# A change to a kernel

A Trainium2 kernel in raw Bass. Each change is traced through the code before it is run; then its result is given, and at the end why.

## The inputs

From the reference program:

~~~python
kernel_name = 'mk_flamingo_gated_d1_seqx_r2_c07e27'
~~~

The reference program's inputs, by name, type and shape:

~~~text
x: float32 [32, 100, 512]
ctx_1024: float32 [32, 722, 512]
g_xattn: float32 [1]
g_ffn: float32 [1]
L0_xattn_wq: float32 [512, 512]
L0_xattn_bq: float32 [512]
L0_xattn_wk: float32 [512, 512]
L0_xattn_bk: float32 [512]
L0_xattn_wv: float32 [512, 512]
L0_xattn_bv: float32 [512]
L0_xattn_wo: float32 [512, 512]
L0_xattn_bo: float32 [512]
L0_ffn_g_info: float32 [12, 2, 512]
L0_ffn_W_qkv: float32 [512, 1536]
L0_ffn_W_proj: float32 [512, 512]
L0_ffn_b_proj: float32 [512]
~~~

## The kernel

This version passes the check below. Parts that the changes do not touch are left out, as marked.

~~~python
from contextlib import ExitStack
import numpy as np
import concourse.bass as bass
from concourse import mybir
F32 = mybir.dt.float32
F32R = mybir.dt.float32r
ALU = mybir.AluOpType
ACT = mybir.ActivationFunctionType
AX = mybir.AxisListType
P = 128
B, S, D = 32, 100, 512
C = 722
H, HD = 16, 32
KT = D // P
HPT = P // HD
REG = 5
ROWS = B * S
EPS = 1e-5
LOGIT_SCALE = HD ** -0.5
THRESHOLD = 0.9
MASKED = 2.0 ** 100
class Tally:
    def __init__(self, sem, base=0):
        self.sem, self.base, self.n = sem, base, 0
# ... lines 25 to 27 left out
    def wait(self, engine, back=0):
        engine.wait_ge(self.sem, self.base + (self.n - back))
class Memory:
    def __init__(self, nc, ctx, prefix):
        self.nc, self.ctx, self.prefix = nc, ctx, prefix
    def sb(self, name, shape, dt=F32):
        return self.ctx.enter_context(self.nc.sbuf_tensor(self.prefix + name, shape, dt))
    def ps(self, name, shape):
        return self.ctx.enter_context(self.nc.psum_tensor(self.prefix + name, shape, F32))
    def sem(self, name):
        return self.ctx.enter_context(self.nc.semaphore(self.prefix + name))
def f32(ap):
    return ap.bitcast(F32)
def repeated(ap, dim, times):
    shape = list(ap.shape)
    shape[dim] = times
    return ap.broadcast_to(shape)
def row_of(vector, partitions):
    return repeated(vector.rearrange("(a n) -> a n", a=1), 0, partitions)
def three_products(pe, out, left_hi, left_lo, right_hi, right_lo, first, last):
    pe.matmul(out, left_hi, right_hi, start=first, stop=False)
    pe.matmul(out, left_hi, right_lo, start=False, stop=False)
    return pe.matmul(out, left_lo, right_hi, start=False, stop=last)
class Shared:
# ... lines 52 to 66 stand in the diff
GB = 4
GROUPS = B // GB
GS = GB * S
def stage_queries(nc, shared, x, wq, bq, ident_dram, q_parts, context, wk, wv):
    with ExitStack() as ctx:
        m = Memory(nc, ctx, "q_")
        ident = shared.ident
        w_raw = m.sb("w_raw", [P, KT, D])
        w_hi, w_lo = m.sb("w_hi", [P, KT, D], F32R), m.sb("w_lo", [P, KT, D], F32R)
        bias = m.sb("bias", [P, KT])
        eps = m.sb("eps", [P, 1])
        rows = m.sb("rows", [S, GB, D])
        stats, moments = m.sb("stats", [S, GB, 6]), m.sb("moments", [S, GB, 2])
        std, rstd = m.sb("std", [S, GB]), m.sb("rstd", [S, GB])
        normed = m.sb("normed", [S, GB, D])
# ... lines 82 to 85 left out
        bank = [m.ps(f"bank{i}", [P, 512]) for i in range(8)]
        turned, product = bank[:4], bank[4:]
        loaded, w_split, rows_in = m.sem("loaded"), m.sem("w_split"), m.sem("rows_in")
# ... lines 89 to 97 left out
        def all_groups(engine, body):
            body(0, 0)
            with engine.Fori(0, (GROUPS - 4) // 2) as u:
# ... lines 101 to 105 left out
        def _(sp):
            sp.dma_start(rows[:], x_groups[0]).then_inc(rows_in, 16)
            sp.dma_start(w_raw[:], wq.rearrange("(k p) n -> p k n", p=P)).then_inc(loaded, 16)
            sp.dma_start(bias[:], bq.rearrange("(k p) -> p k", p=P), allow_slow_non_contiguous=True).then_inc(loaded, 16)
            sp.dma_start(ident[:], ident_dram).then_inc(shared.ident_in, 16)
            def load(g):
                sp.wait_ge(normed_ready, g)
                sp.dma_start(rows[:], x_groups[g]).then_inc(rows_in, 16)
            def store(g, odd):
                sp.wait_ge(q_hi_ready, g * KT + KT)
                sp.wait_ge(q_lo_ready, g * KT + KT)
                for part, tile in enumerate((q_hi[odd], q_lo[odd])):
                    dst = q_parts[part].rearrange("(k p) n -> p k n", p=P)
                    sp.dma_start(dst[:, :, bass.ds(g * GS, GS)], f32(tile[:])).then_inc(stored[odd], 16)
            def body(g, odd, *at_the_end):
                if not at_the_end:
# ... lines 122 to 128 stand in the diff
            for odd in range(2):
                sp.wait_ge(stored[odd], 16 * GROUPS)
        @block.vector
        def _(dve):
            dve.memset(eps[:], EPS).then_inc(eps_set, 1)
            STEPS = GB + GB + 1
            def normalise(g, follows=True):
                step = Tally(dve_step, g * STEPS)
                dve.wait_ge(rows_in, g * 16 + 16)
                for r in range(GB):
                    step.done(dve.bn_stats(stats[:, r, :], rows[:, r, :]))
                step.wait(dve)
# ... lines 141 to 148 left out
                for r in range(GB):
                    last = dve.tensor_scalar(normed[:, r, :], rows[:, r, :], moments[:, r, 0:1],
                                             rstd[:, r:r + 1], ALU.subtract, ALU.mult)
                last.then_inc(normed_ready, 1)
            def split_rows(g, odd):
                for k in range(KT):
                    dve.wait_ge(xt_hi_ready, g * KT + k + 1)
                    dve.tensor_tensor(xt_lo[odd][:, k, :], turned[k][:, 0:GS], xt_hi[odd][:, k, :],
                                      ALU.subtract).then_inc(xt_lo_ready, 1)
            def split_queries(g, odd):
                for k in range(KT):
                    dve.wait_ge(q_hi_ready, g * KT + k + 1)
                    dve.scalar_tensor_tensor(q_lo[odd][:, k, :], product[k][:, 0:GS], bias[:, k:k + 1],
                                             q_hi[odd][:, k, :], ALU.add, ALU.subtract).then_inc(q_lo_ready, 1)
# ... lines 163 to 171 left out
            dve.tensor_tensor(w_lo[:], w_raw[:], w_hi[:], ALU.subtract).then_inc(w_split, 1)
# ... lines 173 to 176 left out
        def _(act):
# ... lines 178 to 181 left out
            def split_rows(g, odd):
                for k in range(KT):
                    act.wait_ge(turned_ready, g * KT + k + 1)
                    act.activation(xt_hi[odd][:, k, :], turned[k][:, 0:GS], ACT.Copy).then_inc(xt_hi_ready, 1)
# ... lines 186 to 200 left out
            act.activation(w_hi[:], w_raw[:], ACT.Copy).then_inc(w_split, 1)
# ... lines 202 to 205 left out
        def _(pe):
            pe.wait_ge(shared.ident_in, 16)
            def turn(g):
                pe.wait_ge(normed_ready, g + 1)
                for k in range(KT):
                    for r in range(GB):
                        last = pe.transpose(turned[k][:, r * S:(r + 1) * S],
                                            normed[:, r, k * P:(k + 1) * P], ident[0:S, 0:S])
                    last.then_inc(turned_ready, 1)
            def project(g, odd, follows):
                pe.wait_ge(xt_lo_ready, g * KT + KT)
                for n in range(KT):
                    if follows:
                        pe.wait_ge(q_lo_ready, (g - 1) * KT + n + 1)
                    for k in range(KT):
                        cols = slice(n * P, (n + 1) * P)
                        last = three_products(pe, product[n][:, 0:GS], w_hi[:, k, cols], w_lo[:, k, cols],
                                              xt_hi[odd][:, k, :], xt_lo[odd][:, k, :], k == 0, k == KT - 1)
                    last.then_inc(product_ready, 1)
            def body(g, odd, more_turns=True, more_rows=True):
                if more_turns:
                    pe.wait_ge(xt_lo_ready, g * KT + KT)
                    turn(g + 1)
                project(g, odd, not (isinstance(g, int) and g == 0))
            turn(0)
# ... lines 231 to 237 stand in the diff
MAX_HALVES = (slice(0, HALF), slice(C - HALF, C))
STACK = 3 * HD
SROWS = STACK + HPT
VW = 2 * HD + 2
HG = 2
PR = 4
V_PARTS, K_PARTS = 4, 2
V_HELD = 4
PARTS = {"values": V_PARTS, "keys": K_PARTS}
def front_plan():
    plan, peaks = [], 0
    parts = [(t, p) for t in range(CT) for p in range(V_PARTS)]
    spread = len(parts) - V_HELD
    for n, (t, p) in enumerate(parts[:spread]):
        plan.append(("values", t, p))
        while peaks < H and peaks * spread < n * H:
            plan.append(("peak", peaks, 0))
            peaks += 1
            if peaks % HPT == 2 and peaks > HPT:
                plan.append(("shift", peaks // HPT - 1, 0))
# ... lines 258 to 266 stand in the diff
        if 0 < h < H:
            plan.append(("scores", h, 0))
        if with_next:
            at = sum(WORK_AFTER[:h])
            plan += FIRST_WORK[at:at + WORK_AFTER[h]]
        if h == 1:
            plan.append(("shift", KT - 1, 0))
# ... lines 274 to 291 stand in the diff
        key_bias = m.sb("key_bias", [P, KT])
# ... lines 293 to 299 stand in the diff
        prob = [m.sb(f"prob{i}", [P, CT, S]) for i in range(2)]
        parted = [m.sb(f"parted{i}", [P, CT, 2, S], F32R) for i in range(PR)]
        mixed = m.sb("mixed", [VW, H, S])
        work = [m.ps(f"work{i}", [P, 512]) for i in range(2)]
        pair = [m.ps(f"pair{i}", [P, 2, 512]) for i in range(2)]
# ... lines 305 to 311 stand in the diff
        peak_full, peak_done = m.sem("peak_full"), m.sem("peak_done")
        shift_full, shift_done = m.sem("shift_full"), m.sem("shift_done")
        scores_full, exp_hi_done, exp_done = m.sem("scores_full"), m.sem("exp_hi_done"), m.sem("exp_done")
        p_lo_done, mix_done = m.sem("p_lo_done"), m.sem("mix_done")
        mixed_done, stored = m.sem("mixed_done"), m.sem("stored")
        block = ctx.enter_context(nc.Block())
        def c_rows(t):
            return P if t < CT - 1 else C_LAST
        def stack_queries(engine, b, half):
            heads = slice(half * H // 2, (half + 1) * H // 2)
            for n, part in enumerate((0, 0, 1)):
                src = q_parts[part].rearrange("(h d) n -> d h n", d=HD)[:, heads, bass.ds(b * S, S)]
                engine.dma_start(f32(q_stack[n * HD:(n + 1) * HD, heads, :]), src).then_inc(q_in[half], 16)
        @block.sync
        def _(sp):
            sp.dma_start(neg_ident[:], neg_ident_dram).then_inc(consts_in, 16)
            sp.dma_start(key_bias[:], bk.rearrange("(k p) -> p k", p=P), allow_slow_non_contiguous=True).then_inc(consts_in, 16)
            def stack_keys(n):
                for j in range(HPT):
                    for place, part in enumerate((k_hi, k_lo, k_hi)):
                        sp.dma_start(f32(k_stack[place * HD:(place + 1) * HD, n * HPT + j, 0:C]),
                                     f32(part[n % 2][j * HD:(j + 1) * HD, :])).then_inc(k_in[n], 16)
            def store_mix(b):
                sp.wait_ge(mixed_done, (b + 1) * (H // HG))
                for n in range(2):
                    dst = mix_parts[n].rearrange("(h d) n -> d h n", d=HD)[:, :, bass.ds(b * S, S)]
# ... lines 338 to 352 stand in the diff
                    stack_keys(n)
                store_mix(b)
            shared.load_weights(sp, next_weights)
            store_mix(B - 1)
# ... lines 357 to 365 stand in the diff
                pool.memset(f32(part), value).then_inc(cleared, 1)
        @block.scalar
        def _(act):
            def split_weights(n, hi):
                act.wait_ge(w_in[n], 16)
                act.activation(hi[:], raw_w[n][:], ACT.Copy).then_inc(w_hi_done, 1)
            split_weights(0, wk_hi)
            act.wait_ge(consts_in, 32)
# ... lines 374 to 380 stand in the diff
                    if kind == "values":
# ... lines 382 to 391 stand in the diff
                            before = (n + 2) % KT
                            times = 0 if b is None else b + 1
                            act.wait_ge(k_in[before], (times + (1 if n >= 2 else 0)) * 16 * 3 * HPT)
                        cols = HALVES[half]
                        ins = act.activation(k_hi[n % 2][:, cols], bank[:, 0:cols.stop - cols.start],
                                             ACT.Identity, bias=key_bias[:, n:n + 1])
                    ins.then_inc(work_hi, 1)
                elif kind == "scores":
                    act.wait_ge(scores_full, b * H + i + 1)
                    logits = pair[i % 2][:, :, 0:CT // 2 * S].rearrange("p a (t s) -> p a t s", s=S)
                    if i >= PR:
                        act.wait_ge(mix_done, b * H + i - PR + 1)
                    act.activation(parted[i % PR][:, :, 0, :].rearrange("p (a t) s -> p a t s", a=2), logits,
                                   ACT.Exp).then_inc(exp_hi_done, 1)
                    if i >= 2:
                        act.wait_ge(p_lo_done, b * H + i - 1)
                    act.activation(prob[i % 2][:, :, :].rearrange("p (a t) s -> p a t s", a=2), logits,
                                   ACT.Exp).then_inc(exp_done, 1)
                    if with_next and i % (H // 2) == H // 2 - 1:
                        stack_queries(act, b + 1, i // (H // 2))
            for kind, i, part in FIRST_WORK:
# ... lines 413 to 419 stand in the diff
            for kind, i, part in batch_plan(False):
                emit(kind, i, part, B - 1)
        @block.vector
        def _(dve):
# ... lines 424 to 435 stand in the diff
                    if kind == "values":
                        r = c_rows(i)
# ... lines 438 to 449 stand in the diff
                        ins = dve.scalar_tensor_tensor(k_lo[n % 2][:, cols], bank[:, 0:cols.stop - cols.start],
                                                       key_bias[:, n:n + 1], k_hi[n % 2][:, cols],
                                                       ALU.add, ALU.subtract)
                    ins.then_inc(work_lo, 1)
                elif kind == "peak":
                    dve.wait_ge(peak_full, b * H + i + 1)
                    dve.tensor_reduce(peak[:, i:i + 1], pair[i % 2][0:S, :, 0:HALF], AX.XY, ALU.max
                                      ).then_inc(peak_done, 1)
                elif kind == "shift":
                    dve.wait_ge(shift_full, b * KT + i + 1)
                    dve.tensor_tensor(q_stack[STACK:SROWS, i * HPT:(i + 1) * HPT, :],
                                      repeated(shift_bank[0:HPT, :].unsqueeze(1), 1, HPT),
                                      repeated(neg_ident[:].unsqueeze(2), 2, S), ALU.mult
                                      ).then_inc(shift_done, 1)
                elif kind == "scores":
                    dve.wait_ge(exp_done, b * H + i + 1)
                    if i >= PR:
                        dve.wait_ge(mix_done, b * H + i - PR + 1)
                    p = parted[i % PR]
                    dve.tensor_tensor(p[:, :, 1, :], prob[i % 2][:], p[:, :, 0, :], ALU.subtract
                                      ).then_inc(p_lo_done, 1)
                elif kind == "mix" and i % HG == HG - 1:
                    g = i // HG
                    dve.wait_ge(mix_done, b * H + i + 1)
                    if g == 0 and stored_before:
                        dve.wait_ge(stored, b * 48)
                    dve.tensor_reduce(mixed[:, g * HG:(g + 1) * HG, :],
                                      mix[g % 2][0:VW, 0:HG * 2 * S].rearrange("p (h a s) -> p h s a", a=2, s=S),
                                      AX.X, ALU.add).then_inc(mixed_done, 1)
            for kind, i, part in FIRST_WORK:
# ... lines 480 to 486 stand in the diff
                for kind, i, part in batch_plan(True):
                    emit(kind, i, part, b)
            for kind, i, part in batch_plan(False):
                emit(kind, i, part, B - 1)
        @block.tensor
# ... lines 492 to 516 stand in the diff
                                                  wk_lo[:, k, wcols], ct_hi[:, k, cols], ct_lo[:, k, cols],
                                                  k == 0, k == KT - 1)
                    else:
                        r = c_rows(i)
                        cols = slice(i * P, i * P + r)
                        for k in range(part * KT // V_PARTS, (part + 1) * KT // V_PARTS):
                            last = three_products(pe, bank[0:r, :], ct_hi[:, k, cols], ct_lo[:, k, cols],
                                                  wv_hi[:, k, :], wv_lo[:, k, :], k == 0, k == KT - 1)
                    if part == PARTS.get(kind, 1) - 1:
                        last.then_inc(work_full, 1)
                elif kind == "peak":
                    if i % (H // 2) == 0:
                        pe.wait_ge(q_in[i // (H // 2)], b * 48 + 48)
# ... lines 530 to 533 left out
                    for bank, cols in enumerate(MAX_HALVES):
                        last = pe.matmul(pair[i % 2][0:S, bank, 0:HALF], q_stack[0:STACK, i, :],
                                         k_stack[0:STACK, i, cols], start=True, stop=True)
                    last.then_inc(peak_full, 1)
                elif kind == "shift":
                    pe.wait_ge(peak_done, b * H + (i + 1) * HPT)
                    if i >= 1:
                        pe.wait_ge(shift_done, b * KT + i)
                    pe.transpose(shift_bank[0:HPT, :], peak[:, i * HPT:(i + 1) * HPT], ident[0:S, 0:S]
                                 ).then_inc(shift_full, 1)
                elif kind == "scores":
                    if i % HPT == 0:
                        pe.wait_ge(shift_done, b * KT + i // HPT + 1)
                    if i < 2:
                        pe.wait_ge(peak_done, b * H + H - 1 + i)
# ... lines 549 to 557 stand in the diff
                    g, at = divmod(i, HG)
                    if i == 0:
                        pe.wait_ge(shift_done, b * KT + KT)
                        pe.wait_ge(work_lo, work_use("values", CT - 1, b)[1] + 1)
                    if at == 0 and g >= 2:
# ... lines 563 to 570 stand in the diff
                if (kind, i, part) == ("keys", 0, 0):
# ... lines 572 to 578 stand in the diff
            for kind, i, part in batch_plan(False):
                emit(kind, i, part, B - 1)
TILES = ROWS // P
A_LOADS = 2 + HPT
A_STEPS = 2
X1_STEPS = 4
SIM_STEPS = 6
def stage_rows(nc, shared, x, mix_parts, prob_sums, inverses, bv, g_xattn, bo, g_info, w_qkv, x1_dram, qk_parts, values_dram,
               sim_dram):
    with ExitStack() as ctx:
        m = Memory(nc, ctx, "r_")
        ident = shared.ident
        raw = shared.raw_w + [m.sb(f"raw{i}", [P, KT, D]) for i in range(2, 4)]
        w_hi = [m.sb(f"w_hi{i}", [P, KT, D], F32R) for i in range(4)]
        w_lo = [m.sb(f"w_lo{i}", [P, KT, D], F32R) for i in range(4)]
        gate, gate_bias = m.sb("gate", [P, 1]), m.sb("gate_bias", [P, D])
        guide, guide_sq = m.sb("guide", [P, D]), m.sb("guide_sq", [P, D])
# ... lines 596 to 601 left out
        x_rows = m.sb("x_rows", [P, D])
        at_hi, at_lo = m.sb("at_hi", [P, KT, P], F32R), m.sb("at_lo", [P, KT, P], F32R)
        x1, normed = m.sb("x1", [P, D]), m.sb("normed", [P, D])
        nt_hi, nt_lo = m.sb("nt_hi", [P, KT, P], F32R), m.sb("nt_lo", [P, KT, P], F32R)
        stats, moments, std, rstd = m.sb("stats", [P, 6]), m.sb("moments", [P, 2]), m.sb("std", [P, 1]), m.sb("rstd", [P, 1])
        qkv = m.sb("qkv", [P, 3, D])
        q_sq, q_dot = m.sb("q_sq", [P, D]), m.sb("q_dot", [P, D])
# ... lines 609 to 613 left out
        turned_x, mixed = m.ps("turned_x", [P, KT, P]), m.ps("mixed", [P, D])
        turned_qk = [m.ps(f"turned_{name}", [P, KT, P]) for name in ("q", "k")]
        product = [m.ps(f"product{i}", [P, D]) for i in range(3)]
        consts_in, w_hi_done, w_lo_done = m.sem("consts_in"), m.sem("w_hi_done"), m.sem("w_lo_done")
        w_in = [m.sem(f"w_in{i}") for i in range(2, 4)]
# ... lines 619 to 631 left out
        def _(sp):
            by_row = lambda dram: dram.rearrange("h (a n) -> (h a) n", a=P // H)
            sp.dma_start(sums[:], by_row(prob_sums)).then_inc(sums_in, 16)
            def load_weights(n):
                src = w_qkv[:, (n - 1) * D:n * D]
                sp.dma_start(raw[n][:], src.rearrange("(k p) n -> p k n", p=P)).then_inc(w_in[n - 2], 16)
# ... lines 638 to 641 left out
            def load_inverses(t):
                for j in range(HPT):
                    src = inverses.rearrange("(k a) n -> a k n", a=HPT)[j:j + 1, :, bass.ds(t * P, P)]
                    sp.dma_start(parts[j * HD:(j + 1) * HD, 2, :, :], repeated(src, 0, HD)).then_inc(a_in, 16)
# ... lines 646 to 726 left out
        def _(act):
            def split_weights(n):
                if n < 2:
                    act.wait_ge(shared.w_in[n], 32)
                else:
                    act.wait_ge(w_in[n - 2], 16)
                act.activation(w_hi[n][:], raw[n][:], ACT.Copy).then_inc(w_hi_done, 1)
# ... lines 734 to 739 left out
            def split_attn(t, follows=True):
# ... lines 741 to 743 left out
                act.activation(at_hi[:], attn[:], ACT.Copy).then_inc(a_hi, 1)
# ... lines 745 to 747 left out
            def split_normed(t):
                act.wait_ge(n_turned, t + 1)
                act.activation(nt_hi[:], turned_x[:], ACT.Copy).then_inc(n_hi, 1)
            def queries(t, stored_before):
# ... lines 752 to 755 left out
                act.activation(qkv[:, 0, :], product[0][:], ACT.Copy).then_inc(q_out, 1)
            def keys(t):
                act.wait_ge(kv_full, 2 * t + 1)
                act.activation(qkv[:, 1, :], product[1][:], ACT.Copy).then_inc(kv_out, 1)
            def values(t, stored_before):
# ... lines 761 to 763 left out
                act.activation(qkv[:, 2, :], product[2][:], ACT.Copy).then_inc(kv_out, 1)
# ... lines 765 to 767 left out
            def split_qk(t, stored_before=True):
                if stored_before:
                    act.wait_ge(qk_stored, 64 * t)
                for n, scale in enumerate((-LOGIT_SCALE, 1.0)):
                    act.wait_ge(qk_turned, 2 * t + n + 1)
                    act.activation(qk_hi[n][:], turned_qk[n][:], ACT.Copy, scale=scale).then_inc(qk_hi_done, 1)
            def body(t, before=2, more_attn=True):
# ... lines 775 to 782 left out
                keys(t)
                values(t, before > 0)
# ... lines 785 to 798 left out
            keys(TILES - 1)
            values(TILES - 1, True)
            split_qk(TILES - 1)
        @block.vector
        def _(dve):
            dve.wait_ge(sums_in, 16)
            dve.reciprocal(sums[:], sums[:]).then_inc(sums_done, 1)
            def split_weights(n):
                dve.wait_ge(w_hi_done, n + 1)
                dve.tensor_tensor(w_lo[n][:], raw[n][:], w_hi[n][:], ALU.subtract).then_inc(w_lo_done, 1)
# ... lines 809 to 811 left out
            by_head = guide[:].rearrange("p (h d) -> p h d", d=HD)
# ... lines 813 to 816 left out
            step.done(dve.tensor_reduce(guide_norm[:, 0, :], guide_sq[:].rearrange("p (h d) -> p h d", d=HD),
# ... lines 818 to 821 left out
            step.done(dve.tensor_tensor(by_head, by_head, repeated(guide_norm[:, 2, :].unsqueeze(2), 2, HD), ALU.mult))
            step.done(dve.tensor_scalar(gate_bias[:], gate_bias[:], gate[:], None, ALU.mult))
            step.wait(dve)
            def split_attn(t):
                dve.wait_ge(a_hi, t + 1)
                dve.tensor_tensor(at_lo[:], attn[:], at_hi[:], ALU.subtract).then_inc(a_lo, 1)
            def residual(t, stored_before):
# ... lines 829 to 846 left out
                dve.tensor_scalar(normed[:], x1[:], moments[:, 0:1], rstd[:], ALU.subtract, ALU.mult
                                  ).then_inc(normed_ready, 1)
            def split_normed(t):
                dve.wait_ge(n_hi, t + 1)
                dve.tensor_tensor(nt_lo[:], turned_x[:], nt_hi[:], ALU.subtract).then_inc(n_lo, 1)
            def query_sums(t):
                step = Tally(sim_step, t * SIM_STEPS + 1)
                dve.wait_ge(q_sq_done, t + 1)
                step.done(dve.tensor_reduce(sq_sum[:], q_sq[:].rearrange("p (h d) -> p h d", d=HD), AX.X, ALU.add))
# ... lines 856 to 858 left out
                step.done(dve.tensor_reduce(dot_sum[:], q_dot[:].rearrange("p (h d) -> p h d", d=HD), AX.X, ALU.add))
# ... lines 860 to 871 left out
            def split_qk(t, stored_before=True):
                if stored_before:
                    dve.wait_ge(qk_stored, 64 * t)
                for n, scale in enumerate((-LOGIT_SCALE, 1.0)):
                    dve.wait_ge(qk_hi_done, 2 * t + n + 1)
                    dve.scalar_tensor_tensor(qk_lo[n][:], turned_qk[n][:], scale, qk_hi[n][:], ALU.mult,
                                             ALU.subtract).then_inc(qk_lo_done, 1)
# ... lines 879 to 901 left out
        def _(pe):
# ... lines 903 to 909 left out
            def turn_normed(t):
                pe.wait_ge(normed_ready, t + 1)
                for k in range(KT):
                    last = pe.transpose(turned_x[:, k, :], normed[:, k * P:(k + 1) * P], ident[:])
# ... lines 914 to 928 left out
            def turn_qk(t, follows=True):
# ... lines 930 to 933 left out
                for n in range(2):
                    for k in range(KT):
                        last = pe.transpose(turned_qk[n][:, k, :], qkv[:, n, k * P:(k + 1) * P], ident[:])
# ... lines 937 to 954 left out
SIDE = REG + 1
QR = S + SIDE
PAIRS = B // 2
QUAD = 4
QUADS = B // QUAD
SCORE_ROWS = STACK + 2
QUERIES_AT = S
TW = QUERIES_AT + S + 2 * SIDE
A_PAIR_LOADS = 10
def stage_self(nc, shared, qk_parts, values_dram, sim_dram, x1_dram, table_dram, g_ffn, w_proj, b_proj, fold_dram,
               out):
    with ExitStack() as ctx:
        m = Memory(nc, ctx, "s_")
        ident = shared.ident
        fold = m.sb("fold", [QR, 2, S])
        raw = m.sb("raw", [P, KT, D])
        w_hi, w_lo = m.sb("w_hi", [P, KT, D], F32R), m.sb("w_lo", [P, KT, D], F32R)
        gate, gate_bias = m.sb("gate", [P, 1]), m.sb("gate_bias", [S, D])
# ... lines 973 to 979 left out
        q_stack = [m.sb(f"q_stack{i}", [SCORE_ROWS, H, 2 * QR], F32R) for i in range(2)]
        k_stack = [m.sb(f"k_stack{i}", [SCORE_ROWS, H, 2 * S], F32R) for i in range(2)]
        unit_column = m.sb("unit_column", [STACK, 1])
        values = m.sb("values", [S, D])
        x1 = m.sb("x1", [S, D])
# ... lines 985 to 987 left out
        mixed = m.sb("mixed", [QR, D])
        ot_hi, ot_lo = m.sb("ot_hi", [P, KT, S], F32R), m.sb("ot_lo", [P, KT, S], F32R)
        y = m.sb("y", [S, D])
# ... lines 991 to 993 left out
        consts_in, w_in = m.sem("consts_in"), m.sem("w_in")
# ... lines 995 to 1004 left out
        cleared = m.sem("cleared")
        block = ctx.enter_context(nc.Block())
        def all_batches(engine, body):
            for i in range(QUAD):
                body(i, min(i, 2), False)
            with engine.Fori(1, QUADS - 1) as u:
# ... lines 1011 to 1015 left out
        def _(sp):
# ... lines 1017 to 1020 left out
            def load_stacks(first, buf):
                for stack, parts, at in ((q_stack, (0, 0, 1), SIDE), (k_stack, (2, 3, 2), 0)):
                    for n, part in enumerate(parts):
                        src = qk_parts[part].rearrange("(h d) n -> d h n", d=HD)[:, :, bass.ds(first * S, 2 * S)]
                        sp.dma_start(f32(stack[buf][n * HD:(n + 1) * HD, :, at:at + 2 * S]), src
                                     ).then_inc(pair_in[buf], 16)
            def load_tables(first, buf):
                for odd in range(2):
                    of_batch = table_dram[bass.ds(first + odd, 1)].rearrange("a r n -> r a n")
                    at = QUERIES_AT + odd * SIDE
                    sp.dma_start(f32(k_stack[buf][STACK:SCORE_ROWS, :, odd * S:(odd + 1) * S]),
                                 repeated(of_batch[:, :, 0:S], 1, H)).then_inc(pair_in[buf], 16)
                    sp.dma_start(f32(q_stack[buf][STACK:SCORE_ROWS, :, odd * QR:(odd + 1) * QR]),
                                 repeated(of_batch[:, :, at:at + QR], 1, H)).then_inc(pair_in[buf], 16)
            def load_values(b):
                sp.dma_start(values[:], values_dram[bass.ds(b * S, S), :]).then_inc(v_in, 16)
# ... lines 1037 to 1047 left out
            sp.dma_start(raw[:], w_proj.rearrange("(k p) n -> p k n", p=P)).then_inc(w_in, 16)
# ... lines 1049 to 1074 left out
        def _(pool):
            unit = repeated(repeated(unit_column[:].unsqueeze(2), 1, H), 2, REG)
            for n, (buf, at) in enumerate(((0, REG), (0, 2 * QR - 1), (1, REG), (1, 2 * QR - 1))):
                if n:
                    pool.wait_ge(cleared, n)
                pool.memset(f32(q_stack[buf][0:STACK, :, at:at + 1]), 0.0).then_inc(cleared, 1)
            pool.wait_ge(cleared, 4)
            pool.memset(unit_column[:], 1.0).then_inc(cleared, 1)
            pool.wait_ge(cleared, 5)
            def copy_registers(buf, pairs_before):
                pool.wait_ge(pair_in[buf], (pairs_before + 1) * 16 * A_PAIR_LOADS)
                for to, at in ((0, SIDE), (2 * QR - SIDE, SIDE + S)):
                    rows = q_stack[buf][0:STACK, :, at:at + REG]
                    pool.tensor_tensor(q_stack[buf][0:STACK, :, to:to + REG], rows, unit, ALU.mult
# ... lines 1089 to 1103 left out
        def _(act):
            def exponentials(b, j, follows=True):
# ... lines 1106 to 1108 left out
                for k in range(KT):
                    at = j * KT + k
                    last = act.activation(prob[:, j, k, :], scores[0:QR, j, k * S:(k + 1) * S], ACT.Exp,
                                          bias=shift[:, at:at + 1], scale=-1.0, accum_out=total[:, at:at + 1])
                last.then_inc(exp_done, 1)
            def turn_back(b, n):
                act.wait_ge(p_turned, b * HPT + n + 1)
                act.activation(pt[:, n * HPT:(n + 1) * HPT, :],
                               turned[0][0:S, 0:HPT * QR].rearrange("p (j q) -> p j q", j=HPT), ACT.Copy
# ... lines 1118 to 1125 left out
            act.wait_ge(w_in, 16)
            act.activation(w_hi[:], raw[:], ACT.Copy).then_inc(w_split, 1)
# ... lines 1128 to 1131 left out
        def _(dve):
# ... lines 1133 to 1143 left out
            step.done(dve.tensor_tensor(spread[:, 0:1], ends_all[:, 1:2], ends_all[:, 0:1], ALU.subtract))
# ... lines 1145 to 1148 left out
            step.done(dve.tensor_scalar(sim[:], sim[:], ends_all[:, 0:1], spread[:, 1:2], ALU.subtract, ALU.mult))
# ... lines 1150 to 1177 left out
            def weigh(b):
                dve.wait_ge(mix_full, b + 1)
                dve.wait_ge(inv_done, b + 1)
                dve.tensor_tensor(mixed[:].rearrange("p (m a d) -> p m a d", a=HPT, d=HD),
                                  mix_bank[0:QR, :].rearrange("p (m a d) -> p m a d", a=HPT, d=HD),
                                  repeated(inv[:].rearrange("p (a m) -> p m a", m=KT).unsqueeze(3), 3, HD),
                                  ALU.mult).then_inc(mixed_done, 1)
            def split_mix(b):
# ... lines 1186 to 1189 left out
                dve.tensor_tensor(ot_lo[:], turned[1][:, 0:KT * S].rearrange("p (k s) -> p k s", k=KT), ot_hi[:],
                                  ALU.subtract).then_inc(ot_lo_done, 1)
# ... lines 1192 to 1211 left out
            dve.tensor_tensor(w_lo[:], raw[:], w_hi[:], ALU.subtract).then_inc(w_split, 1)
# ... lines 1213 to 1217 left out
        def _(pe):
            pe.wait_ge(ends_step, 3)
            pe.transpose(mix_bank[0:1, 0:B], ends[:, 0:1], ident[0:B, 0:B])
            pe.transpose(mix_bank[0:1, B:2 * B], ends[:, 1:2], ident[0:B, 0:B]).then_inc(ends_turned, 1)
# ... lines 1222 to 1225 left out
            pe.wait_ge(cleared, 4)
            def score(b, i, pairs_before):
# ... lines 1228 to 1231 left out
                for j in range(HPT):
                    for k in range(KT):
                        h = k * HPT + j
                        last = pe.matmul(scores[0:QR, j, k * S:(k + 1) * S], q_stack[buf][:, h, odd * QR:(odd + 1) * QR],
                                         k_stack[buf][:, h, odd * S:(odd + 1) * S], start=True, stop=True)
                    last.then_inc(scored, 1)
            def turn_probs(b, n):
                pe.wait_ge(exp_done, b * HPT + n + 1)
                for k in range(KT):
                    last = pe.transpose(turned[n % 2][0:S, k * QR:(k + 1) * QR], prob[:, n, k, :],
                                        ident[0:QR, 0:QR])
                last.then_inc(p_turned, 1)
            def mix(b, n):
                for k in range(KT):
                    cols = slice((k * HPT + n) * HD, (k * HPT + n + 1) * HD)
                    last = pe.matmul(mix_bank[0:QR, cols], pt[:, n * KT + k, :], values[:, cols],
# ... lines 1248 to 1266 left out
            def body(b, i, follows, last, step):
# ... lines 1268 to 1271 left out
                mix(b, 0)
                pe.wait_ge(pt_dve, 3 * b + 2)
                turn_probs(b, 3)
                mix(b, 1)
                pe.wait_ge(pt_act, b + 1)
                mix(b, 2)
                pe.wait_ge(pt_dve, 3 * b + 3)
                mix(b, 3)
                if follows:
                    project(b - 1, 1)
                if not last:
                    at = (i + 1) % QUAD
                    score(b + 1, at, step + (i + 1) // QUAD)
# ... lines 1285 to 1300 left out
def flamingo_block(nc, x, ctx_1024, g_xattn, g_ffn, wq, bq, wk, bk, wv, bv, wo, bo, g_info, w_qkv, w_proj, b_proj,
                   ident, neg_ident, fold, out):
    q_parts = nc.dram_tensor("q_parts", [2, D, ROWS], F32).ap()
    mix_parts = nc.dram_tensor("mix_parts", [2, D, ROWS], F32).ap()
    prob_sums = nc.dram_tensor("prob_sums", [H, ROWS], F32).ap()
    inverses = nc.dram_tensor("inverses", [H, ROWS], F32).ap()
    x1 = nc.dram_tensor("x1", [ROWS, D], F32).ap()
    qk_parts = nc.dram_tensor("qk_parts", [4, D, ROWS], F32).ap()
    values = nc.dram_tensor("values", [ROWS, D], F32).ap()
# ... lines 1310 to 1312 left out
    with ExitStack() as ctx:
        shared = Shared(nc, ctx)
        stage_queries(nc, shared, x, wq, bq, ident, q_parts, ctx_1024, wk, wv)
        stage_cross(nc, shared, ctx_1024, bk, neg_ident, q_parts, mix_parts, prob_sums, (wo, w_qkv[:, 0:D]))
        stage_rows(nc, shared, x_rows, mix_parts, prob_sums, inverses, bv, g_xattn, bo, g_info, w_qkv, x1, qk_parts,
                   values, sim)
        stage_self(nc, shared, qk_parts, values, sim, x1, tables, g_ffn, w_proj, b_proj, fold,
                   out.rearrange("b s d -> (b s) d"))
INPUTS = ["x", "ctx_1024", "g_xattn", "g_ffn", "L0_xattn_wq", "L0_xattn_bq", "L0_xattn_wk", "L0_xattn_bk",
          "L0_xattn_wv", "L0_xattn_bv", "L0_xattn_wo", "L0_xattn_bo", "L0_ffn_g_info", "L0_ffn_W_qkv",
          "L0_ffn_W_proj", "L0_ffn_b_proj"]
def kernel(**inputs):
    import concourse.bacc as bacc
    from concourse.bass_utils import run_bass_kernel_spmd
    fold = np.zeros((2, QR, S), np.float32)
    for odd in range(2):
        rows, copies = (0, S) if odd else (SIDE, 0)
        for q in range(S):
            fold[odd, rows + q, q] = 0.5 if q < REG else 1.0
# ... lines 1332 to 1337 stand in the diff
    args = [nc.dram_tensor(f"in_{name}", a.shape, mybir.dt.from_np(a.dtype), kind="ExternalInput").ap()
            for name, a in arrays.items()]
    out = nc.dram_tensor("out", (B, S, D), F32, kind="ExternalOutput").ap()
    flamingo_block(nc, *args, out)
    result = run_bass_kernel_spmd(nc, [{f"in_{name}": a for name, a in arrays.items()}], core_ids=[0])
    return result.results[0]["out"]
~~~

## The check

Each version is built for the chip and then run in the instruction-level simulator with its race detector on. The run must end, and the outputs must be finite and agree with the reference within bounds. A version can fail by a data race, a semaphore race, a deadlock, NaN or inf, wrong values, a read of memory that it has not written, or a refusal by the build. The simulator fills memory that was never written with NaN and refuses most reads of bytes that still belong to an earlier tile.

## Change 1, to the kernel above

~~~diff
--- before.py
+++ after.py
@@ -52,15 +52,12 @@
     def __init__(self, nc, ctx):
         m = Memory(nc, ctx, "e_")
         self.ident = m.sb("ident", [P, P])
-        self.rows = m.sb("rows", [P, CT, D])
+        self.columns = m.sb("columns", [P, KT, C])
         self.raw_w = [m.sb(f"raw_w{n}", [P, KT, D]) for n in range(2)]
-        self.ident_in, self.rows_in = m.sem("ident_in"), m.sem("rows_in")
+        self.ident_in, self.columns_in = m.sem("ident_in"), m.sem("columns_in")
         self.w_in = [m.sem(f"w_in{n}") for n in range(2)]
-    def load_rows(self, engine, context, b):
-        whole = (CT - 1) * P
-        engine.dma_start(self.rows[:, 0:CT - 1, :], context[b, 0:whole, :].rearrange("(t p) d -> p t d", p=P)
-                         ).then_inc(self.rows_in, 16)
-        engine.dma_start(self.rows[0:C_LAST, CT - 1, :], context[b, whole:C, :]).then_inc(self.rows_in, 16)
+    def load_columns(self, engine, context, b):
+        engine.dma_start(self.columns[:], context[b].rearrange("(k p) c -> p k c", p=P)).then_inc(self.columns_in, 16)
     def load_weights(self, engine, weights):
         for n, w in enumerate(weights):
             engine.dma_start(self.raw_w[n][:], w.rearrange("(k p) n -> p k n", p=P)).then_inc(self.w_in[n], 16)
@@ -122,7 +119,7 @@
                     load(g + 3)
                 store(g, odd)
             load(1)
-            shared.load_rows(sp, context, 0)
+            shared.load_columns(sp, context, 0)
             load(2)
             shared.load_weights(sp, (wk, wv))
             all_groups(sp, body)
@@ -231,7 +228,6 @@
             pe.wait_ge(w_split, 2)
             all_groups(pe, body)
 CT = -(-C // P)
-CPAD = CT * P
 C_LAST = C - (CT - 1) * P
 HALF = (C // 2 + 1) // 2 * 2
 HALVES = (slice(0, HALF), slice(HALF, C))
@@ -258,9 +254,9 @@
     plan += [("peak", n, 0) for n in range(peaks, H)]
     held = [("values", t, p) for t, p in parts[spread:]]
     return plan + held[:2] + [("scores", 0, 0)] + held[2:]
-WORK = [("turn", t) for t in range(CT)] + [("keys", n) for n in range(2 * KT)]
+WORK = [("split", k) for k in range(KT)] + [("keys", n) for n in range(2 * KT)]
 FIRST_WORK = [(kind, i, p) for kind, i in WORK for p in range(PARTS.get(kind, 1))]
-WORK_AFTER = (1, 1, 2, 1, 1, 1, 1, 2, 1, 1, 2, 1, 1, 2, 1, 1, 1, 1)
+WORK_AFTER = (2, 2) + (1,) * H
 def batch_plan(with_next):
     plan = front_plan()
     for h in range(H + 2):
@@ -274,18 +270,17 @@
         if h >= 2:
             plan.append(("mix", h - 2, 0))
     return plan
-A_USES = CT + CT + 2 * KT
-A_FIRST = CT + 2 * KT
+A_USES = CT + 2 * KT
+A_FIRST = 2 * KT
 def work_use(kind, index, b):
     if kind == "values":
         return index, A_FIRST + b * A_USES + index
-    at = WORK.index((kind, index))
-    return (at, at) if b is None else (CT + at, A_FIRST + b * A_USES + CT + at)
+    return (index, index) if b is None else (CT + index, A_FIRST + b * A_USES + CT + index)
 def stage_cross(nc, shared, context, bk, neg_ident_dram, q_parts, mix_parts, prob_sums, next_weights):
     with ExitStack() as ctx:
         m = Memory(nc, ctx, "c_")
-        ident, rows, raw_w = shared.ident, shared.rows, shared.raw_w
-        rows_in, w_in = shared.rows_in, shared.w_in
+        ident, columns, raw_w = shared.ident, shared.columns, shared.raw_w
+        columns_in, w_in = shared.columns_in, shared.w_in
         neg_ident = m.sb("neg_ident", [HPT, HPT])
         wk_hi, wk_lo = m.sb("wk_hi", [P, KT, D], F32R), m.sb("wk_lo", [P, KT, D], F32R)
         wv_hi, wv_lo = m.sb("wv_hi", [P, KT, D], F32R), m.sb("wv_lo", [P, KT, D], F32R)
@@ -293,7 +288,7 @@
         ct_hi, ct_lo = m.sb("ct_hi", [P, KT, C], F32R), m.sb("ct_lo", [P, KT, C], F32R)
         k_hi = [m.sb(f"k_hi{i}", [P, C], F32R) for i in range(2)]
         k_lo = [m.sb(f"k_lo{i}", [P, C], F32R) for i in range(2)]
-        k_stack = m.sb("k_stack", [SROWS, H, CPAD], F32R)
+        k_stack = m.sb("k_stack", [SROWS, H, C], F32R)
         q_stack = m.sb("q_stack", [SROWS, H, S], F32R)
         v = m.sb("v", [P, CT, H, VW], F32R)
         peak = m.sb("peak", [S, H])
@@ -305,7 +300,8 @@
         mix = [m.ps(f"mix{i}", [P, 512]) for i in range(2)]
         shift_bank = mix[0][:, HG * 2 * S:HG * 2 * S + S]
         consts_in, w_hi_done, w_lo_done = m.sem("consts_in"), m.sem("w_hi_done"), m.sem("w_lo_done")
-        cleared = m.sem("cleared")
+        cleared, padded = m.sem("cleared"), m.sem("padded")
+        ct_hi_done, ct_lo_done = m.sem("ct_hi_done"), m.sem("ct_lo_done")
         q_in = [m.sem(f"q_in{half}") for half in range(2)]
         k_in = [m.sem(f"k_in{n}") for n in range(KT)]
         work_full, work_hi, work_lo = m.sem("work_full"), m.sem("work_hi"), m.sem("work_lo")
@@ -338,15 +334,15 @@
                     sp.dma_start(dst, mixed[n * HD:(n + 1) * HD, :, :]).then_inc(stored, 16)
                 sp.dma_start(prob_sums.rearrange("(a h) n -> a h n", a=1)[:, :, bass.ds(b * S, S)],
                              mixed[2 * HD:2 * HD + 1, :, :]).then_inc(stored, 16)
-            sp.wait_ge(cleared, 2)
+            sp.wait_ge(cleared, 1)
             for half in range(2):
                 stack_queries(sp, 0, half)
             for n in range(KT):
-                sp.wait_ge(work_lo, CT + 2 * n + 2)
+                sp.wait_ge(work_lo, 2 * n + 2)
                 stack_keys(n)
             with sp.Fori(0, B - 1) as b:
-                sp.wait_ge(work_full, b * A_USES + WORK.index(("turn", CT - 1)) + 1)
-                shared.load_rows(sp, context, b + 1)
+                sp.wait_ge(ct_lo_done, b * KT + KT)
+                shared.load_columns(sp, context, b + 1)
                 for n in range(KT):
                     use = work_use("keys", 2 * n + 1, b)[1]
                     sp.wait_ge(work_lo, use + 1)
@@ -357,9 +353,8 @@
             sp.wait_ge(stored, 48 * B)
         @block.gpsimd
         def _(pool):
-            fills = [(k_stack[:, :, C:CPAD], 0.0), (k_stack[STACK:SROWS, :, 0:C], 1.0),
-                     (v[:, CT - 1, :, :], 0.0), (v[0:C_LAST, CT - 1, :, 2 * HD:2 * HD + 1], 1.0),
-                     (v[:, 0:CT - 1, :, 2 * HD + 1:VW], 0.0), (v[:, 0:CT - 1, :, 2 * HD:2 * HD + 1], 1.0)]
+            fills = [(k_stack[STACK:SROWS, :, :], 1.0), (v[:, :, :, 2 * HD + 1:VW], 0.0),
+                     (v[:, :, :, 2 * HD:2 * HD + 1], 1.0)]
             for n, (part, value) in enumerate(fills):
                 if n:
                     pool.wait_ge(cleared, n)
@@ -374,7 +369,13 @@
             def emit(kind, i, part, b, with_next=False):
                 if part < PARTS.get(kind, 1) - 1:
                     return
-                if kind in ("values", "turn", "keys"):
+                if kind == "split":
+                    after = 0 if b is None else b + 1
+                    act.wait_ge(columns_in, after * 16 + 16)
+                    if i == 0 and b is not None:
+                        act.wait_ge(work_full, work_use("values", CT - 1, b)[1] + 1)
+                    act.activation(ct_hi[:, i, :], columns[:, i, :], ACT.Copy).then_inc(ct_hi_done, 1)
+                elif kind in ("values", "keys"):
                     local, use = work_use(kind, i, b)
                     bank = work[local % 2]
                     act.wait_ge(work_full, use + 1)
@@ -382,10 +383,6 @@
                         r = c_rows(i)
                         ins = act.activation(v[0:r, i, :, 0:HD],
                                              bank[0:r, :].rearrange("p (h d) -> p h d", d=HD), ACT.Copy)
-                    elif kind == "turn":
-                        r = c_rows(i)
-                        ins = act.activation(ct_hi[:, :, i * P:i * P + r],
-                                             bank[:, 0:KT * r].rearrange("p (k c) -> p k c", k=KT), ACT.Copy)
                     else:
                         n, half = divmod(i, 2)
                         if half == 0 and not (b is None and n < 2):
@@ -413,7 +410,7 @@
                 if (kind, i, part) == ("keys", 0, 0):
                     split_weights(1, wv_hi)
                 emit(kind, i, part, None)
-            act.wait_ge(cleared, 6)
+            act.wait_ge(cleared, 3)
             with act.Fori(0, B - 1) as b:
                 for kind, i, part in batch_plan(True):
                     emit(kind, i, part, b, True)
@@ -424,12 +421,19 @@
             def split_weights(n, hi, lo):
                 dve.wait_ge(w_hi_done, n + 1)
                 dve.tensor_tensor(lo[:], raw_w[n][:], hi[:], ALU.subtract).then_inc(w_lo_done, 1)
+            for i in range(2):
+                dve.memset(pair[i][P // 2:P, 1, (CT // 2 - 1) * S:CT // 2 * S], 0.0).then_inc(padded, 1)
             split_weights(0, wk_hi, wk_lo)
             dve.wait_ge(consts_in, 32)
             def emit(kind, i, part, b, stored_before=True):
                 if part < PARTS.get(kind, 1) - 1:
                     return
-                if kind in ("values", "turn", "keys"):
+                if kind == "split":
+                    after = 0 if b is None else b + 1
+                    dve.wait_ge(ct_hi_done, after * KT + i + 1)
+                    dve.tensor_tensor(ct_lo[:, i, :], columns[:, i, :], ct_hi[:, i, :], ALU.subtract
+                                      ).then_inc(ct_lo_done, 1)
+                elif kind in ("values", "keys"):
                     local, use = work_use(kind, i, b)
                     bank = work[local % 2]
                     dve.wait_ge(work_hi, use + 1)
@@ -438,12 +442,6 @@
                         ins = dve.tensor_tensor(v[0:r, i, :, HD:2 * HD],
                                                 bank[0:r, :].rearrange("p (h d) -> p h d", d=HD),
                                                 v[0:r, i, :, 0:HD], ALU.subtract)
-                    elif kind == "turn":
-                        r = c_rows(i)
-                        cols = slice(i * P, i * P + r)
-                        ins = dve.tensor_tensor(ct_lo[:, :, cols],
-                                                bank[:, 0:KT * r].rearrange("p (k c) -> p k c", k=KT),
-                                                ct_hi[:, :, cols], ALU.subtract)
                     else:
                         n, half = divmod(i, 2)
                         cols = HALVES[half]
@@ -480,7 +478,7 @@
                 if (kind, i, part) == ("keys", 0, 0):
                     split_weights(1, wv_hi, wv_lo)
                 emit(kind, i, part, None)
-            dve.wait_ge(cleared, 6)
+            dve.wait_ge(cleared, 3)
             for kind, i, part in batch_plan(True):
                 emit(kind, i, part, 0, False)
             with dve.Fori(1, B - 1) as b:
@@ -492,25 +490,18 @@
         def _(pe):
             pe.wait_ge(consts_in, 32)
             def emit(kind, i, part, b):
-                if kind in ("values", "turn", "keys"):
+                if kind in ("values", "keys"):
                     local, use = work_use(kind, i, b)
                     bank = work[local % 2]
                     if part == 0 and not (b is None and local < 2):
                         pe.wait_ge(work_lo, use - 1)
                         pe.wait_ge(work_hi, use - 1)
-                    if kind == "turn":
-                        if i == 0:
-                            pe.wait_ge(rows_in, 32 if b is None else b * 32 + 64)
-                        r = c_rows(i)
-                        for k in range(KT):
-                            last = pe.transpose(bank[:, k * r:(k + 1) * r], rows[0:r, i, k * P:(k + 1) * P],
-                                                ident[0:r, 0:r])
-                    elif kind == "keys":
+                    if kind == "keys":
                         n, half = divmod(i, 2)
                         cols = HALVES[half]
-                        if n == 0 and part == 0:
-                            tile_end = -(-cols.stop // P)
-                            pe.wait_ge(work_lo, work_use("turn", tile_end - 1, b)[1] + 1)
+                        if i == 0:
+                            after = 0 if b is None else b + 1
+                            pe.wait_ge(ct_lo_done, after * KT + (part + 1) * KT // K_PARTS)
                         for k in range(part * KT // K_PARTS, (part + 1) * KT // K_PARTS):
                             wcols = slice(n * P, (n + 1) * P)
                             last = three_products(pe, bank[:, 0:cols.stop - cols.start], wk_hi[:, k, wcols],
@@ -549,9 +540,9 @@
                     else:
                         pe.wait_ge(exp_done, b * H + i - 1)
                     for t in range(CT):
-                        col = t % (CT // 2) * S
-                        last = pe.matmul(pair[i % 2][:, t // (CT // 2), col:col + S],
-                                         k_stack[:, i, t * P:(t + 1) * P], q_stack[:, i, :],
+                        col, r = t % (CT // 2) * S, c_rows(t)
+                        last = pe.matmul(pair[i % 2][0:r, t // (CT // 2), col:col + S],
+                                         k_stack[:, i, t * P:t * P + r], q_stack[:, i, :],
                                          start=True, stop=True)
                     last.then_inc(scores_full, 1)
                 elif kind == "mix":
@@ -563,8 +554,9 @@
                         pe.wait_ge(mixed_done, b * (H // HG) + g - 1)
                     pe.wait_ge(p_lo_done, b * H + i + 1)
                     for t in range(CT):
-                        last = pe.matmul(mix[g % 2][0:VW, at * 2 * S:(at + 1) * 2 * S], v[:, t, i, :],
-                                         parted[i % PR][:, t, :, :].rearrange("p a s -> p (a s)"),
+                        r = c_rows(t)
+                        last = pe.matmul(mix[g % 2][0:VW, at * 2 * S:(at + 1) * 2 * S], v[0:r, t, i, :],
+                                         parted[i % PR][0:r, t, :, :].rearrange("p a s -> p (a s)"),
                                          start=(t == 0), stop=(t == CT - 1))
                     last.then_inc(mix_done, 1)
             for kind, i, part in FIRST_WORK:
@@ -572,7 +564,8 @@
                     pe.wait_ge(w_lo_done, 1)
                 emit(kind, i, part, None)
             pe.wait_ge(w_lo_done, 2)
-            pe.wait_ge(cleared, 6)
+            pe.wait_ge(cleared, 3)
+            pe.wait_ge(padded, 2)
             with pe.Fori(0, B - 1) as b:
                 for kind, i, part in batch_plan(True):
                     emit(kind, i, part, b)
@@ -1332,6 +1325,7 @@
         for q in range(REG):
             fold[odd, copies + q, q] = 0.5
     arrays = {name: np.ascontiguousarray(inputs[name]) for name in INPUTS}
+    arrays["ctx_1024"] = np.ascontiguousarray(arrays["ctx_1024"].transpose(0, 2, 1))
     arrays |= {"ident": np.eye(P, dtype=np.float32), "neg_ident": -np.eye(HPT, dtype=np.float32),
                "fold": fold}
     nc = bacc.Bacc("TRN2", target_bir_lowering=False, num_devices=1)
~~~

### Trace

1. The diff, in order.
- Shared: `rows` [P,6,512] becomes `columns` [P,4,722]; `rows_in` (two DMAs, +32) becomes `columns_in` (one DMA, +16).
- stage_queries: the first load calls `load_columns`.
- `CPAD` is removed. WORK becomes 4 "split" + 8 "keys". WORK_AFTER becomes (2,2)+16 ones. A_USES becomes 14 and A_FIRST 8.
- `k_stack` shrinks to 722 columns. New semaphores: `padded`, `ct_hi_done`, `ct_lo_done`.
- SP: `cleared` wait 2→1; key uses renumbered; column loads gated by `ct_lo_done`.
- Pool: three fills, so `cleared` ends at 3.
- ACT and DVE: "split" writes `ct_hi` and `ct_lo` from `columns`; DVE zeroes part of `pair`.
- PE: transposes removed; scores and mix use r rows for the last tile.
- Host: `ctx_1024` is transposed to (32,512,722).

2. Constants. CT=6, C_LAST=722−640=82, HALF=362, HALVES widths 362 and 360. `context[b]` is (512,722), and `"(k p) c -> p k c"` gives [128,4,722], the shape of `columns`. `columns` takes 11552 B per partition against 12288 before, and `k_stack` loses 16·46·4=2944 B, so SBUF use falls.

3. Plan count. FIRST_WORK has 4+16=20 entries; WORK_AFTER sums to 4+16=20 over 18 values of h. h=0 gives splits 0,1; h=1 gives splits 2,3; h≥2 gives entry h+2, so h=2 is keys (0,0) and h=17 is keys (7,1). Nothing is dropped. PE's `emit` has no branch for "split" and does nothing there.

4. Work banks. The first pass has uses 0..7. Batch b: values are 8+14b+0..5 and keys 8+14b+6..13. Local parity: values 0 → work[0] at use 8, whose previous user is use 6, also work[0]; keys 0 has local 6 → work[0]. 14 is even, so parity holds in every batch. PE's `wait_ge(work_lo, use - 1)` covers use−2. For batch 0 keys 0 (use 14) it asks for 13, meaning values 4 is finished. Consistent.

5. Columns counts. The initial load gives `columns_in`=16; the first pass waits 0·16+16. SP at b=0 waits `ct_lo_done >= 4`, then loads batch 1 → 32; ACT at b=0 waits 1·16+16=32. At b=30 SP waits 124 and ACT waits 512, reached by 32 loads. Could the load overwrite columns still being read? `ct_lo_done` comes from DVE's reads, each after `ct_hi_done` from ACT's read of the same slice, so both readers are finished. One DMA is in flight on this semaphore at a time, so the rule in the Trainium skill's DMA page, that only the full 16 means landed, is met.

6. `ct` overwrite. The split for batch b+1 rewrites `ct_hi`/`ct_lo` while PE might still read batch b. ACT at i=0 waits `work_full` for values 5 of b (b=0: 8+5+1=14). Keys of b were issued before values of b on PE, and the Trainium skill's TensorE page says matmuls complete in program order. Splits 1..3 follow this wait on ACT, and DVE follows through `ct_hi_done`. Closed.

7. Is `ct` ready for keys? PE at i=0 waits `after * KT + (part + 1) * 2`: 2 for part 0 (k=0,1), 4 for part 1 (k=2,3). Later keys and values follow on PE. Each `ct_lo_done` implies its `ct_hi`.

8. `k_stack` overwrite, the place that depends on WORK_AFTER. SP rewrites heads 4n..4n+3 after only `wait_ge(work_lo, use + 1)` for keys 2n+1 of the next batch. Are batch b's scores of those heads earlier on PE? Keys (2n+1, 1) is entry 4n+7, issued at h=4n+5, while scores 4n+3 comes at h=4n+3. n=0: 5 against 3; n=3: 17 against 15. In-order matmuls then DVE's increment carry the order to SP. The rescheduled plan keeps the margin.

9. Padding of scores. Tile 5 writes only partitions 0:82 of `pair[i][.,1,200:300]`, yet ACT's `logits` takes all 128. Who wrote 82..127? DVE's memset covers 64..127, columns (6//2−1)·100=200 to 300, exactly the gap. Peaks then write `[0:S, bank, 0:HALF]`, so 82..99 hold peak logits and 100..127 remain zero. The Trainium skill's PSUM page says unwritten bytes of a zero region keep their data and stay readable, so `start=True` does not invalidate them. The memset is fp32 in PSUM, legal for DVE.

10. Is the memset ordered? `pe.wait_ge(padded, 2)` precedes the batch loop; FIRST_WORK touches only `work`. ACT reads after `scores_full`, which follows it. No bank conflict.

11. What do the padded lanes do? Exp runs on unshifted logits in 82..99 and on zeros in 100..127. An overflow needs a logit above about 88; any scaling of the query weights lies in omitted lines, though normalised queries make such a size unlikely. The results enter `prob` and `parted`, but mix reads `parted[i % PR][0:r, t, ...]` and `v[0:r, t, i, :]`, r=82 at t=5, so they cannot reach the output.

12. Unwritten data. `v` rows 82..127 of tile 5, columns 0..63, are never written now, and PE takes only 0:82. Columns 64 and 65 are filled for all tiles. `k_stack` columns above 721 no longer exist, and scores slice `t * P:t * P + r`, ending at 722. Rows 96..99 are 1.0 from fill 0. SP's `stack_keys` writes rows 0..95 only, so waiting for `cleared` 1 loses nothing. PE, ACT and DVE wait for 3, the final count.

13. Removed waits. `rows_in` on PE went with the transposes; the keys' wait on turned tiles became step 7's wait. Mix still waits `work_lo` for values 5, with the renumbered use. `w_lo_done` waits remain, for 1 at keys (0,0) and for 2 before the batch loop.

14. Deadlock in the new order. ACT's splits at h=0 wait for values 5, issued by PE without needing anything later, and for columns loaded at the top of SP's iteration. That iteration starts after `store_mix(b-1)`, whose mixes end the previous batch. PE's keys (0,0) at h=2 needs two splits, placed on ACT at h=0 and on DVE at h=0, both before scores 1. DVE's shift 3 follows its splits 2,3, which need only ACT's splits at h=1. PE's mix 0 comes after shift 3. ACT scores h waits for mix h−4, issued at h−2. No cycle. The last batch omits splits and keys on all engines alike.

15. Operands of the splits: ACT Copy SBUF→F32R and DVE subtract, both SBUF at partition 0 with 722 elements. Legal.

16. Forecast. No fault follows from the printed lines. The riskiest new access is ACT's full-height read of `pair` beyond partition 82, closed by the DVE memset with `pe.wait_ge(padded, 2)`, and by the `0:r` slices in mix. The residue is overflow in lanes nobody consumes. A pass is expected.

Verdict before the run: it passes the check (chance of passing: 87 in 100).

### Result

The version passed the check. It also gave the right result on a Trainium2 chip.

## Why change 1 passed

A near version read memory that it had not written, or went out of bounds:

~~~text
RuntimeError: Attempt to read data for psum tensor c_pair0 (id: 11) accessed memory that's potentially conflicting with
  - q_bank3 (line 36, 
~~~

From that version to this one:

~~~diff
--- before.py
+++ after.py
@@ -301,5 +301,6 @@
         shift_bank = mix[0][:, HG * 2 * S:HG * 2 * S + S]
         consts_in, w_hi_done, w_lo_done = m.sem("consts_in"), m.sem("w_hi_done"), m.sem("w_lo_done")
-        cleared, ct_hi_done, ct_lo_done = m.sem("cleared"), m.sem("ct_hi_done"), m.sem("ct_lo_done")
+        cleared, padded = m.sem("cleared"), m.sem("padded")
+        ct_hi_done, ct_lo_done = m.sem("ct_hi_done"), m.sem("ct_lo_done")
         q_in = [m.sem(f"q_in{half}") for half in range(2)]
         k_in = [m.sem(f"k_in{n}") for n in range(KT)]
@@ -421,4 +422,6 @@
                 dve.wait_ge(w_hi_done, n + 1)
                 dve.tensor_tensor(lo[:], raw_w[n][:], hi[:], ALU.subtract).then_inc(w_lo_done, 1)
+            for i in range(2):
+                dve.memset(pair[i][P // 2:P, 1, (CT // 2 - 1) * S:CT // 2 * S], 0.0).then_inc(padded, 1)
             split_weights(0, wk_hi, wk_lo)
             dve.wait_ge(consts_in, 32)
@@ -563,4 +566,5 @@
             pe.wait_ge(w_lo_done, 2)
             pe.wait_ge(cleared, 3)
+            pe.wait_ge(padded, 2)
             with pe.Fori(0, B - 1) as b:
                 for kind, i, part in batch_plan(True):
~~~

The change narrows scores to `pair[i % 2][0:r, t // (CT // 2), col:col + S]`. For t=5, r is 82, so the matmul leaves partitions 82..127 of half 1, columns 200:300, unwritten. ACT still takes `logits` over all 128 partitions. Peak matmuls fill `[0:S, bank, 0:HALF]`, partitions 0..99, so only 100..127 would have no writer in this stage.

`dve.memset(pair[i][P // 2:P, 1, (CT // 2 - 1) * S:CT // 2 * S], 0.0)` writes 64..127 of those columns in both tensors, and `pe.wait_ge(padded, 2)` puts both memsets before PE's first peak or score. ACT is ordered behind it through `scores_full`.

The near version differs only in the `padded` semaphore, the memset and that wait. Its message names a read of `c_pair0` that meets `q_bank3`, a bank of the earlier stage. The message does not name the instruction; it is likely ACT's first `ACT.Exp` over `logits`. That most reads of bytes that still belong to an earlier tile are refused is the simulator's rule, from the check and the message. The padded results go nowhere: mix reads only `parted[i % PR][0:r, t, :, :]` and `v[0:r, t, i, :]`. The near version on a chip: not run.

The trace in hindsight. The forecast was right, and step 9 decided it, with steps 10 and 11 for order and for the unused lanes. One slip, in step 9: the memset over "64..127" is called "exactly the gap". Its columns 200:300 match, but the gap's partitions are 82..127, so the memset reaches 18 partitions further. Recounting found no other false number.

Step 9 did not say whose bytes 100..127 would otherwise be; the message shows the earlier stage's `q_bank3`.

Step 11 rested partly on left-out lines for the size of the logits. The passing run settles that no overflow failed the check on its inputs, not that none can occur on others.

To carry over. When a matmul output is trimmed to its valid rows while a later engine still reads the full-height PSUM tile, list which partitions and columns have a writer in this stage, and check that the padding write is ordered before the first read.
